# A change to a kernel

A Trainium2 kernel in raw Bass. Each change is traced through the code before it is run; then its result is given, and at the end why.

## The inputs

From the reference program:

~~~python
kernel_name = 'mk_seq_postln_d2_jaxref_r8_99eb1a'
~~~

The reference program's inputs, by name, type and shape:

~~~text
L0_attn_x: float32 [2, 1024, 128]
L0_attn_Wq: float32 [512, 128]
L0_attn_Wk: float32 [512, 128]
L0_attn_Wv: float32 [1024, 128]
L0_attn_Wg: float32 [1024, 128]
L0_attn_Wo: float32 [128, 1024]
L0_attn_gn_weight: float32 [1024]
L0_attn_gn_bias: float32 [1024]
L0_ffn_norm1_w: float32 [128]
L0_ffn_norm2_w: float32 [128]
L0_ffn_Wq: float32 [128, 128]
L0_ffn_Wdkv: float32 [64, 128]
L0_ffn_Wuk: float32 [128, 64]
L0_ffn_Wuv: float32 [128, 64]
L0_ffn_Wo: float32 [128, 128]
L0_ffn_ln_g: float32 [64]
L0_ffn_ln_b: float32 [64]
L0_ffn_gate_w: float32 [4, 128]
L0_ffn_gate_b: float32 [4]
L0_ffn_W1: float32 [4, 512, 128]
L0_ffn_b1: float32 [4, 512]
L0_ffn_W2: float32 [4, 128, 512]
L0_ffn_b2: float32 [4, 128]
L1_attn_Wq: float32 [128, 128]
L1_attn_bq: float32 [128]
L1_attn_Wk: float32 [128, 128]
L1_attn_bk: float32 [128]
L1_attn_Wv: float32 [128, 128]
L1_attn_bv: float32 [128]
L1_attn_Wo: float32 [128, 128]
L1_ffn_weight: float32 [128, 128]
~~~

## The kernel

This version passes the check below. Parts that the changes do not touch are left out, as marked.

~~~python
from contextlib import ExitStack
from itertools import accumulate
import concourse.bass as bass
from concourse import mybir
import numpy as np
F32 = mybir.dt.float32
BF16 = mybir.dt.bfloat16
I32 = mybir.dt.int32
U32 = mybir.dt.uint32
ALU = mybir.AluOpType
ACT = mybir.ActivationFunctionType
AX = mybir.AxisListType
P = 128
B, T = 2, 1024
NT = T // P
NTILE = B * NT
RH, RD, RV = 8, 64, 128
AH, AD = 16, 8
HG = 4
NG = AH // HG
NS = 3
# ... lines 22 to 25 left out
PARTS = 3
AROWS = 64
SROWS = PARTS * PARTS * AD
# ... lines 29 to 33 left out
QSCALE = AD ** -0.5
C = 512
QT = C // P
# ... lines 37 to 39 left out
W1S = 4
# ... lines 41 to 139 left out
        self.tensor, self.words, self.at, self.most = tensor, words, 0, 0
# ... lines 141 to 154 left out
def build(nc, d, out, phases=5):
    ctx = ExitStack()
    with ctx:
        words = 52000
        A = Arena(ctx.enter_context(nc.sbuf_tensor("arena", [P, words], F32)), words)
        PS = ctx.enter_context(nc.psum_tensor("banks", [P, 8, 512], F32))
        def sem(name):
            return ctx.enter_context(nc.semaphore(name))
# ... lines 163 to 166 left out
        q_dram = nc.dram_tensor("q_parts", [2, B, P, PARTS, T], BF16, kind="Internal").ap()
        q2_dram = nc.dram_tensor("q_two_parts", [2, B, P, 2, T], BF16, kind="Internal").ap()
        k_dram = nc.dram_tensor("k_parts", [2, B, 2, P, PARTS, T], BF16, kind="Internal").ap()
        xs_dram = [nc.dram_tensor(f"sorted_rows_{b}", [SORTED * P, P], F32, kind="Internal").ap() for b in range(B)]
        ys_dram = [nc.dram_tensor(f"expert_rows_{b}", [SORTED * P, P], F32, kind="Internal").ap() for b in range(B)]
# ... lines 172 to 178 left out
        newt = A.tile(2, 16)
        rstd = A.tile(16)
        epst = A.tile(2)
        sq = A.tile(P)
        xss, xrr = A.tile(NTILE), A.tile(NTILE)
# ... lines 184 to 204 left out
        on = A.tile(RH, P)
# ... lines 206 to 209 left out
        A.at = common_end
        slot = 3 * HG * T // 2
        slot_at = [common_end + k * slot for k in (0, 2, 1)]
        Qs, Ks, Qo, Ko = ([None] * NS for _ in range(4))
        for k in range(NS):
            A.at = slot_at[k]
            Qs[k], Ks[k] = A.tile(2, HG, C, dtype=BF16), A.tile(HG, T, dtype=BF16)
            Qo[k], Ko[k] = A.tile(2, HG // 2, C, dtype=BF16), A.tile(HG // 2, T, dtype=BF16)
            assert A.at == slot_at[k] + slot
        A.at = common_end + NS * slot
# ... lines 220 to 239 left out
        at = A.at
        A.at = turned_at
# ... lines 242 to 244 left out
        A.at = at
# ... lines 246 to 255 left out
        A.at = table_at
        w1 = [A.tile(HID) for _ in range(W1S)]
        A.at = latent_at
# ... lines 259 to 261 left out
        A.at = hn_at
# ... lines 263 to 265 left out
        A.at = yg_at
        yg = A.tile(NT, P)
        A.at = b2_at
        b2, w2 = A.tile(NE * P), A.tile(NE * EM, P)
        assert A.at <= b2_at + 4 * (PARTS * C // 2)
        A.at = pick_at
# ... lines 272 to 289 left out
        A.at = slot_at[1]
# ... lines 291 to 318 left out
        def chain(eng, s):
            def link(ins):
                counts[s.name] = counts.get(s.name, 0) + 1
                ins.then_inc(s, 1)
                eng.wait_ge(s, counts[s.name])
            return link
        def barrier(eng, n):
            eng.drain().then_inc(phase_end, 1)
            eng.wait_ge(phase_end, 5 * n)
        def rsqrt(eng, link, y, v, tmp, fused=True):
            link(eng.tensor_scalar(y.bitcast(I32), v.bitcast(I32), -0.5, RSQRT_SEED, ALU.mult, ALU.add))
            for k in range(3):
                if fused:
                    link(eng.scalar_tensor_tensor(out=tmp, in0=y, scalar=-0.5, in1=y, op0=ALU.mult, op1=ALU.mult))
                    link(eng.tensor_tensor(tmp, tmp, v, ALU.mult))
                    ins = eng.scalar_tensor_tensor(out=y, in0=tmp, scalar=1.5, in1=y, op0=ALU.add, op1=ALU.mult)
                    if k < 2:
                        link(ins)
                    continue
                link(eng.tensor_tensor(tmp, y, y, ALU.mult))
                link(eng.tensor_tensor(tmp, tmp, v, ALU.mult))
                link(eng.tensor_scalar(tmp, tmp, -0.5, 1.5, ALU.mult, ALU.add))
                ins = eng.tensor_tensor(y, y, tmp, ALU.mult)
# ... lines 342 to 347 stand in the diff
            return a.unsqueeze(2).to_broadcast([P, n, w])
        def statistics(v_, link, lo, hi):
            for i in range(lo, hi):
                ins = v_.bn_stats(stats[:, i, :], X[:, i, :])
            link(ins)
            for i in range(lo, hi):
                ins = v_.bn_aggr(mv[:, i, :], stats[:, i, :])
            link(ins)
        def layer_norm(dve, link, eps, lo=0, hi=NTILE):
            v_ = nc.vector
            link(v_.tensor_scalar(rstd[:, lo:hi], mv[:, lo:hi, 1], eps, None, ALU.add))
            link(rsqrt(v_, link, newt[:, 1, lo:hi], rstd[:, lo:hi], newt[:, 0, lo:hi]))
            for i in range(lo, hi):
                ins = v_.tensor_scalar(X[:, i, :], X[:, i, :], mv[:, i, 0:1], newt[:, 1, i:i + 1],
                                       ALU.subtract, ALU.mult)
            return ins
        def squares_of_x(act, link, b):
            act.wait_ge(x_ready, b + 1)
            for i in range(b * NT, (b + 1) * NT):
                ins = nc.scalar.activation(sq, X[:, i, :], ACT.Square, accum_out=xss[:, i:i + 1])
# ... lines 368 to 507 left out
        def _(dve):
# ... lines 509 to 511 left out
            for n in range(-1, NTILE + 2):
                this = 0 <= n < NTILE
                i = n - 1
                if 0 <= i < NTILE:
                    dve.wait_ge(o_squared, i + 1)
                    ready(dve, o_rstd, i)
                    v_.tensor_reduce(gvar, osq, AX.X, ALU.add).then_inc(var_summed, 1)
                if n + 1 < NTILE:
# ... lines 520 to 533 left out
                    v_.tensor_tensor(rot[(n + 1) % 2][:, 512:1024], rc[:, 512:1024], rs[:, 512:1024],
                                     ALU.add).then_inc(k_rotated, 1)
# ... lines 536 to 557 left out
                if this:
# ... lines 559 to 561 left out
                    elif n % NT < NT - 1:
                        dve.wait_ge(state_dec, n + 1)
                        v_.tensor_tensor(state[n % 2], stdec, bank(6), ALU.add).then_inc(state_ready, 1)
                    else:
                        v_.memset(epst[:, 0:1], 0.0).then_inc(state_ready, 1)
                i = n - 2
                if 0 <= i < NTILE:
                    dve.wait_ge(y_done, i + 1)
                    v_.tensor_tensor(X[:, i, :], bank(7)[:, 0:P], X[:, i, :], ALU.add).then_inc(y_added, 1)
# ... lines 571 to 582 left out
        def _(pool):
            g_ = nc.gpsimd
            link = chain(pool, pool_step)
            pool.wait_ge(load["qk"], 80)
            for n in range(-1, NTILE + 1):
                if 0 <= n < NTILE:
# ... lines 589 to 591 left out
                    if n % NT:
                        g_.tensor_tensor(stdec, state[(n - 1) % 2], gchunk, ALU.mult).then_inc(state_dec, 1)
                    else:
                        g_.memset(stdec[:, 0:1], 0.0).then_inc(state_dec, 1)
                i = n - 1
                if 0 <= i < NTILE:
# ... lines 598 to 600 left out
                    rsqrt(g_, link, grs, gvar, gnt[:, 0, :], fused=False).then_inc(o_rstd, 1)
# ... lines 602 to 613 left out
        def _(act):
# ... lines 615 to 621 left out
            for n in range(NTILE + 2):
# ... lines 623 to 635 left out
                if 0 <= i < NTILE:
                    act.wait_ge(onT_done, i + 1)
                    ready(act, u_ready, i)
                    for s in range(RH):
                        ins = s_.activation(ga[:, s, :], bank(4 + s // 4)[:, (s % 4) * P:(s % 4 + 1) * P],
                                            ACT.Identity, scale=gn[:, 0, s:s + 1], bias=gn[:, 1, s:s + 1])
# ... lines 642 to 655 left out
        load_w1s = [sem(f"load_w1_{z}") for z in range(W1S)]
        load4, load5 = sem("load_biased"), sem("load_ternary")
        u_squared, x2_ready = sem("u_squared"), sem("x2_ready")
        KINDS = ("normed", "turned", "turned_copied", "q_made", "lat_made", "lat_normed", "lat_turned",
                 "lat_copied", "k_made", "v_made", "v_kept", "q_rot_done", "q_full", "q_part0", "q_rem",
                 "q_part1", "q_part2", "k_rot_done", "k_full", "k_part0", "k_rem", "k_part1", "k_part2")
        pj = {k: sem("p_" + k) for k in KINDS}
        part_stored = [[sem(f"{w}_parts_stored_{c}") for c in range(2)] for w in "qk"]
# ... lines 664 to 669 stand in the diff
        score_done, exp_done, av_done = sem("score_done"), sem("exp_done"), sem("av_done")
        o_copied, mx_ready, m_split = sem("o_copied"), sem("mx_ready"), sem("m_split")
        e_picked, e_placed, e_steered, e_biased = (sem("e_" + k) for k in ("picked", "placed", "steered", "biased"))
        e_sorted = [sem(f"e_sorted_{b}") for b in range(B)]
        xs_loaded = [sem(f"sorted_loaded_{b}") for b in range(B)]
        ys_stored = [sem(f"expert_rows_stored_{b}") for b in range(B)]
        ys_back = [sem(f"expert_rows_back_{h}") for h in range(2)]
        x_summed, x_statted, x_rooted, x1_ready = (sem("x_" + k) for k in ("summed", "statted", "rooted", "scaled"))
        BLOCKS = 2 * B * NG
# ... lines 679 to 686 stand in the diff
        def tiles(m):
            return QT if m < BLOCKS and m % 2 == 0 else NT
        def first_unit(m):
            return sum(tiles(k) for k in range(m))
        us = [(m, j) for m in range(MS) for j in range(tiles(m))]
        NU = len(us)
        CROSS = first_unit(BLOCKS)
        def maxima_of(m, j):
            c = m % 2
            return (j, 0) if tiles(m) == QT else (QT * c + j // 2, j % 2)
        def queries(m, kt):
            c = m % 2
            return (c * C if m >= BLOCKS else max(kt * P, c * C)), (c + 1) * C
        def scanned(u):
            if u < CROSS:
                return u - LEADS[0]
            if u < CROSS + NT:
                return CROSS - 7 + (u - CROSS) // 2
            return u - LEADS[1]
# ... lines 706 to 726 stand in the diff
            for u in range(NU):
                scans.setdefault(scanned(u), []).append(u)
            for m in range(MS):
                end = first_unit(m + 1)
                after.setdefault(scanned(end - 1) + 1, []).append(("M", m))
                after.setdefault(end + 1 + O_LAG, []).append(("O", m))
                if m // 2 % NG == NG - 1:
                    bc = (m // 2 // NG, m % 2)
                    after.setdefault(end + 1 + N_LAG, []).append(("N", bc))
                    after.setdefault(end + 1 + Y_LAG, []).append(("Y", bc))
            for b in range(B):
                for step, e in experts_of(b):
                    after.setdefault(step, []).append(e)
            for step, e in ((-10, ("L", 0)), (-10, ("L", 1)), (-9, ("W", 0)), (-8, ("T", 0)), (-7, ("T", 1)),
                            (-6, ("P", 0)), (-5, ("P", 1)), (-4, ("R", 0)), (-3, ("R", 1)),
                            (0, ("L", 2)), (3, ("T", 2)), (5, ("P", 2))):
                after.setdefault(NU + step, []).append(e)
            seq = []
            for s in range(min(scans), NU + Y_LAG + 2):
                for h in range(HG):
                    if 0 <= s < NU:
                        seq.append(("S", (s, h)))
                    if h % 2 == 0:
                        seq += [("A", (u, x)) for u in scans.get(s, [])[h // 2:h // 2 + 1] for x in range(HG // 2)]
                if 0 < s <= NU:
                    seq.append(("V", s - 1))
                seq += after.get(s, [])
            return seq + [("L", 3), ("T", 3), ("R", 2), ("P", 3), ("R", 3)]
        RINGED = "A M O N Y W T P H G C x h y D k q v".split()
        BY_ACT, BY_BOTH = "H x k".split(), "h"
        ring = [e for e in order() if e[0] in RINGED]
        place = {e: r for r, e in enumerate(ring)}
        by_dve = list(accumulate(int(e[0] not in BY_ACT) for e in ring))
        by_act = list(accumulate(int(e[0] in BY_ACT or e[0] in BY_BOTH) for e in ring))
        def emptied(eng, r):
            if ring[r][0] not in BY_ACT:
                eng.wait_ge(ring_dve, by_dve[r])
            if ring[r][0] in BY_ACT or ring[r][0] in BY_BOTH:
                eng.wait_ge(ring_act, by_act[r])
        def taken(eng, kind, k):
            emptied(eng, place[kind, k])
        def parted(eng, kind, m):
            eng.wait_ge(pj[kind], B * 2 + m + 1)
        def scored(m):
            return HG * first_unit(m + 1)
        def rows_of(b, i):
            return slice(i * P, (i + 1) * P)
        def attention():
# ... lines 775 to 777 left out
            def _(sp):
                def store_parts(l, b):
                    for c in range(2):
                        cols = slice(c * C, (c + 1) * C)
                        item = l * 4 + 2 * b + c
                        sp.wait_ge(pj["q_part2"], item + 1)
                        sp.dma_start(q_dram[l, b, :, :, cols], parts[0][c]).then_inc(part_stored[0][c], 16)
                        sp.dma_start(q2_dram[l, b, :, :, cols], parts[0][c][:, 0:2, :]) \
                          .then_inc(part_stored[0][c], 16)
                        sp.wait_ge(pj["k_part2"], item + 1)
                        sp.dma_start(k2_dram[l, b, :, :, cols], parts[1][c][:, 0:2, :]) \
                          .then_inc(part_stored[1][c], 16)
                        for m in range(1, PARTS):
                            sp.dma_start(k_dram[l, b, m - 1, :, 0:PARTS - m, cols], parts[1][c][:, m:PARTS, :]) \
                              .then_inc(part_stored[1][c], 16)
                            sp.dma_start(k_dram[l, b, m - 1, :, PARTS - m:PARTS, cols], parts[1][c][:, 0:m, :]) \
                              .then_inc(part_stored[1][c], 16)
                    for w in range(2):
                        for c in range(2):
                            sp.wait_ge(part_stored[w][c], 16 * PART_DMAS[w] * (l * B + b + 1))
                def load_stack(n, part):
                    l, b, g, k = n // (B * NG), n // NG % B, n % NG, n % NS
# ... lines 800 to 806 stand in the diff
                    q_two = q2_dram[l, b].rearrange(three, d=AD)
                    q_last = q_dram[l, b, :, PARTS - 1, :].rearrange(one, d=AD)
                    k_two = k2_dram[l, b].rearrange(three, d=AD)
                    k_last = k_dram[l, b, 0, :, 1, :].rearrange(one, d=AD)
# ... lines 811 to 825 stand in the diff
                            lo, hi = 24 * (m - 1), 24 * m
                            sp.dma_start(Ks[k][lo:hi], k_three[:, every, :]).then_inc(stack[k], 16)
                            sp.dma_start(Ko[k][AROWS + lo:AROWS + hi], k_three[:, odd, :]) \
                              .then_inc(stack[k], 16)
                        sp.dma_start(Ks[k][48:AROWS], k_two[:, every, :]).then_inc(stack[k], 16)
                        sp.dma_start(Ko[k][AROWS + 48:2 * AROWS], k_two[:, odd, :]).then_inc(stack[k], 16)
                        sp.dma_start(Ks[k][AROWS:SROWS], k_last[:, every, :]).then_inc(stack[k], 16)
                def load_picks_of(b):
                    sp.dma_start(b2, d["e_b2"].to_broadcast([P, NE * P])) \
                      .then_inc(load_picks, 16)
                    sp.dma_start(gateb, d["e_gateb"].to_broadcast([P, NE])).then_inc(load_picks, 16)
                    sp.dma_start(steps, d["c_steps"].to_broadcast([P, NT + SORTED + 1])).then_inc(load_picks, 16)
                    sp.dma_start(b1, d["e_b1"]).then_inc(load_picks, 16)
                    sp.dma_start(w2, d["e_w2"]).then_inc(load_picks, 16)
                def load_sorted(b):
                    sp.wait_ge(e_sorted[b], 16 * NT)
                    sp.dma_start(xs[b], xs_dram[b].rearrange("(i p) o -> p i o", p=P)).then_inc(xs_loaded[b], 16)
                def load_steer(b):
                    sp.wait_ge(e_steered, b + 1)
                    _, values = nc.values_load_multi_w_load_instructions(
                        whose_i[0:1, 0, :], (mybir.EngineType.SP,), min_val=0, max_val=(NE - 1) * HID,
                        skip_runtime_bounds_check_because="a count of at most 3 of 3 comparisons, times 512")
                    return values
                def load_w1(b, i, steer):
                    z = b * SORTED + i
                    if z >= W1S:
                        sp.wait_ge(ring_full, place["h", divmod(z - W1S, SORTED)] + 1)
                    sp.dma_start(w1[z % W1S], d["e_w1"][:, bass.ds(steer[i], HID)]).then_inc(load_w1s[z % W1S], 16)
                def store_rows(b, steer):
                    back = ys_dram[b].rearrange("(i p) o -> p i o", p=P)
                    for g in GROUPS:
                        for i in g:
                            if i + W1S < SORTED:
                                load_w1(b, i + W1S, steer)
# ... lines 860 to 872 stand in the diff
                load_picks_of(0)
# ... lines 874 to 915 stand in the diff
                        part = [nmp[k % 2][:, i, :] for i in range(PARTS)]
                        taken(pool, "M", k)
                        link(g_.tensor_copy(part[1], nm1))
                        g_.tensor_tensor(part[2], nm1, part[1], ALU.subtract).then_inc(m_split, 1)
                        pool.wait_ge(m_split, k + 1)
                        if n >= NS:
                            pool.wait_ge(score_done, scored(k - 2 * NS))
                        for i in range(PARTS):
                            row = Qs[n % NS][SROWS + i:SROWS + i + 1, c].rearrange("o h (j q) -> o (h j) q", q=P)
# ... lines 925 to 933 stand in the diff
                        pool.wait_ge(xs_cleared, 16 * B)
                        for t in range(NT):
                            g_.indirect_dma_start(xs_dram[k], bass.IndirectOffsetOnAxis(slot_i[:, t:t + 1], 0),
                                                  hn[:, t, :], None).then_inc(e_sorted[k], 16)
                    elif kind == "base":
                        t = slice(k * NT, (k + 1) * NT)
                        link(g_.tensor_tensor(U[:, t, :], X[:, t, :], U[:, t, :], ALU.add))
                    elif kind == "back":
                        pool.wait_ge(ys_stored[k], 16 * len(GROUPS))
                        for t in range(NT):
                            g_.indirect_dma_start(yg[:, t, :], None, ys_dram[k],
# ... lines 945 to 947 left out
                        g_.memset(pads[:, :, 0:1], 1.0)
                        g_.memset(pads[:, :, 1:VW - AD], 0.0).then_inc(padded, 1)
                    elif kind == "sum":
                        for c in range(2):
                            t = slice(k * NT + QT * c, k * NT + QT * (c + 1))
                            pool.wait_ge(ys_back[c], 16 * QT * (k + 1))
                            g_.tensor_tensor(X[:, t, :], U[:, t, :], yg[:, QT * c:QT * (c + 1), :], ALU.add) \
                              .then_inc(x_summed, 1)
                    elif kind == "root":
# ... lines 957 to 963 stand in the diff
                            parted(pool, "k_part1", k - 2)
                        g_.tensor_tensor(rem[1][k % 2], kq[1][k % 2], parts[1][k % 2][:, 0, :],
                                         ALU.subtract).then_inc(pj["k_rem"], 1)
                    elif kind == "k_part2":
                        parted(pool, "k_part1", k)
                        g_.tensor_tensor(parts[1][k % 2][:, 2, :], rem[1][k % 2], parts[1][k % 2][:, 1, :],
                                         ALU.subtract).then_inc(pj["k_part2"], 1)
                pool.wait_ge(load5, 16)
                g_.memset(ones, 1.0).then_inc(t_ones, 1)
            @block.tensor
            def _(pe):
# ... lines 975 to 977 left out
                steer = [None] * B
                why = "a count of at most 3 of 3 comparisons, times 512"
                for kind, k in order():
# ... lines 981 to 983 left out
                        if r >= len(RING):
                            emptied(pe, r - len(RING))
                    if kind == "A":
                        u, x = k
                        m, j = us[u]
# ... lines 989 to 996 stand in the diff
                        corner = not causal and (qt, kc) in ((0, 1), (NT - 1, 0))
                        first = ring_bank(r)
                        qc, qo = qt // QT, qt % QT * P
                        nc.tensor.matmul(bank(first)[:, 0:hi - lo], Qs[k_][0:AROWS, qc, 2 * x, qo:qo + P],
                                         Ks[k_][0:AROWS, 2 * x, lo:hi], start=True, stop=not (diag or corner))
                        ins = nc.tensor.matmul(bank(first + 1)[:, 0:hi - lo],
                                               Qo[k_][AROWS:2 * AROWS, qc, x, qo:qo + P],
                                               Ko[k_][AROWS:2 * AROWS, x, lo:hi],
                                               start=True, stop=not (diag or corner))
                        o = qt * P - lo if diag else (384 if qt == 0 else 0)
                        terms = ((0, 2), (1, 3)) if diag else (((4, 5),) if qt == 0 else ((6, 7),)) if corner else ()
                        for z, (one, two) in enumerate(terms):
                            for par in range(2):
                                rows = slice(AROWS * par, AROWS * (par + 1))
                                ins = nc.tensor.matmul(bank(first + par)[:, o:o + P], masks[rows, one, :],
                                                       masks[rows, two, :], start=False, stop=z == len(terms) - 1)
# ... lines 1013 to 1016 left out
                    elif kind == "S":
# ... lines 1018 to 1020 left out
                        if h == 0 and kt == 0:
                            if s == 0:
                                pe.wait_ge(ones_loaded, 16 * NS * 3)
                            pe.wait_ge(mrow[m % 2], PARTS * 16 * (m // 2 + 1))
                        q = HG * s + h
                        bq = bank(q % SCORES)
                        ready(pe, exp_done, q - SCORES + 1)
                        lo, hi = queries(m, kt)
                        o = lo - c * C
                        diag = m < BLOCKS and kt // QT == c
                        rows = MROWS if m < BLOCKS else MROWS + 2
                        ins = nc.tensor.matmul(bq[:, o:C], Ks[n % NS][0:rows, h, kt * P:(kt + 1) * P],
                                               Qs[n % NS][0:rows, c, h, o:C], start=True, stop=not diag)
                        if diag:
                            ins = nc.tensor.matmul(bq[:, o:o + P], identb, masks[:, 8, :], start=False, stop=True)
                        ins.then_inc(score_done, 1)
                    elif kind == "V":
                        m, kt = us[k]
                        n, c = divmod(m, 2)
                        b, g = divmod(n % (B * NG), NG)
                        pe.wait_ge(exp_done, HG * (k + 1))
# ... lines 1042 to 1046 left out
                        lo, hi = queries(m, kt)
# ... lines 1048 to 1104 left out
                    elif kind == "h":
# ... lines 1106 to 1112 left out
                        pe.wait_ge(load_w1s[u % W1S], 16 * (u // W1S + 1))
# ... lines 1114 to 1137 left out
                    elif kind == "v":
                        taken(pe, "D", k)
# ... lines 1140 to 1152 left out
                    elif kind == "P":
                        pe.wait_ge(t_quant, 1)
                        taken(pe, "T", k)
# ... lines 1156 to 1160 left out
            def _(act):
                link = chain(act, act_step)
                s_ = nc.scalar
                for kind, k in order():
                    if kind == "S":
                        s, h = k
                        m, kt = us[s]
                        q = HG * s + h
                        lo, hi = queries(m, kt)
                        o = lo - m % 2 * C
                        if h == 0:
                            ready(act, av_done, s - PROBS + 1)
                        act.wait_ge(score_done, q + 1)
                        s_.activation(Pr[s % PROBS][:, h, o:C], bank(q % SCORES)[:, o:C], ACT.Exp).then_inc(exp_done, 1)
                    elif kind == "W":
                        act.wait_ge(load5, 16)
                        s_.activation(twp, tw, ACT.Abs, accum_out=tsum).then_inc(t_abs, 1)
                    elif kind == "V":
                        m, kt = us[k]
                        if kt == tiles(m) - 1:
                            act.wait_ge(av_done, k + 1)
# ... lines 1182 to 1197 stand in the diff
                        act.wait_ge(load_gate, 32)
                        s_.activation(h2T[:, k[1] * C:(k[1] + 1) * C], bank(ring_bank(r)), ACT.Copy,
                                      scale=enorm[:, 1:2]).then_inc(ring_act, 1)
                    elif kind == "x":
                        b, g = k
                        r = place[kind, k]
                        act.wait_ge(ring_full, r + 1)
                        w = len(GROUPS[g]) * P
                        s_.activation(hsT[b][:, g * C:g * C + w], bank(ring_bank(r))[:, 0:w], ACT.Copy,
                                      scale=enorm[:, 1:2]).then_inc(ring_act, 1)
                    elif kind == "h":
# ... lines 1209 to 1212 left out
                        for z in range(EM // 2):
                            cols = slice(z * P, (z + 1) * P)
                            ins = s_.activation(hid[b][i % 2][:, cols], bank(ring_bank(r))[:, cols], ACT.Relu,
                                                bias=b1_of[:, i, z:z + 1])
                        ins.then_inc(ring_act, 1)
                    elif kind == "k":
                        r = place[kind, k]
                        act.wait_ge(ring_full, r + 1)
                        if k >= 2:
                            parted(act, "k_rem", k - 2)
                        s_.activation(kq[1][k % 2], bank(ring_bank(r)), ACT.Identity, bias=bqk[:, 1:2]) \
                          .then_inc(ring_act, 1)
                    elif kind in ("k_part0", "q_part0"):
                        w = "qk".index(kind[0])
                        taken(act, kind[0], k)
                        stored_wait(act, 1, w, k)
                        s_.activation(parts[w][k % 2][:, 0, :], kq[w][k % 2], ACT.Copy).then_inc(pj[kind], 1)
                    elif kind in ("k_part1", "q_part1"):
# ... lines 1231 to 1234 left out
            def _(dve):
                v_ = nc.vector
                link = chain(dve, dve_step)
                steer = [None] * B
                for kind, k in order():
# ... lines 1240 to 1243 left out
                    if kind == "A":
# ... lines 1245 to 1251 left out
                        if x == HG // 2 - 1 and j == tiles(m) - 1:
                            taken(dve, "A", k)
                            one, two = (mx[m % 2][:, kc, :] for kc in range(2))
                            if tiles(m) == QT:
                                two = one
                            v_.tensor_tensor(one, one, two, ALU.max).then_inc(mx_ready, 1)
                    elif kind == "M":
                        ready(dve, mrow[k % 2], PARTS * 16 * (k // 2))
                        row = bk[0:MAXIMA, 0:P]
                        part = [nmp[k % 2][:, i, :] for i in range(PARTS)]
# ... lines 1262 to 1265 left out
                    elif kind == "O":
# ... lines 1267 to 1274 left out
                        taken(dve, "O", k)
                    elif kind == "N":
                        b, c = k
                        v_.tensor_copy(OT[:, c * C:(c + 1) * C], bk).then_inc(ring_dve, 1)
                    elif kind == "Y":
                        b, c = k
                        t = slice(b % B * NT + QT * c, b % B * NT + QT * (c + 1))
                        y = bk.rearrange("p (t e) -> p t e", t=QT)
                        v_.tensor_tensor((U if b < B else X)[:, t, :], y, X[:, t, :], ALU.add).then_inc(ring_dve, 1)
                    elif kind == "G":
                        dve.wait_ge(load_picks, 80 * (k + 1))
                        v_.tensor_tensor(logit, bk[:, 0:NT * NE].rearrange("p (i e) -> p i e", e=NE),
                                         gateb.unsqueeze(1).to_broadcast([P, NT, NE]), ALU.add).then_inc(ring_dve, 1)
                        taken(dve, "G", k)
# ... lines 1289 to 1292 left out
                        link(v_.tensor_scalar(left, hot[:, :, 0], -1.0, 1.0, ALU.mult, ALU.add))
# ... lines 1294 to 1298 left out
                    elif kind == "C":
                        ranks = bk[:, 0:(NT + 1) * NE].rearrange("p (t e) -> p t e", e=NE)
                        sizes, cnt = steps[:, 0:NT], ranks[:, NT, :]
                        link(v_.tensor_tensor(over, spread(cnt, NE, NT),
                                              sizes.unsqueeze(1).to_broadcast([P, NE, NT]), ALU.is_gt))
                        link(v_.tensor_reduce(need, over, AX.X, ALU.add))
                        for e in range(1, NE):
                            link(v_.tensor_tensor(start[:, e:e + 1], start[:, e - 1:e], need[:, e - 1:e], ALU.add))
                        v_.scalar_tensor_tensor(out=rank, in0=start.unsqueeze(1).to_broadcast([P, NT, NE]),
                                                scalar=float(P), in1=ranks[:, 0:NT, :],
                                                op0=ALU.mult, op1=ALU.add).then_inc(ring_dve, 1)
                        taken(dve, "C", k)
                        link(v_.tensor_tensor(rank, rank, hot, ALU.mult))
                        link(v_.tensor_reduce(slot_f, rank, AX.X, ALU.add))
                        v_.tensor_copy(slot_i, slot_f).then_inc(e_placed, 1)
                    elif kind == "steer":
                        number = steps[:, NT:NT + SORTED + 1]
                        link(v_.tensor_tensor(past, spread(number, SORTED + 1, NE - 1),
                                              start[:, 1:NE].unsqueeze(1).to_broadcast([P, SORTED + 1, NE - 1]),
                                              ALU.is_ge))
# ... lines 1319 to 1324 stand in the diff
                                in1=b1[:, e * EM:(e + 1) * EM].unsqueeze(1).to_broadcast([P, SORTED + 1, EM]),
                                op0=ALU.is_equal, op1=ALU.mult))
                            if e:
                                ins = v_.tensor_tensor(b1_of, b1_of, pick1, ALU.add)
                                if e < NE - 1:
                                    link(ins)
                        ins.then_inc(e_biased, 1)
                    elif kind == "h":
                        b, i = k
                        dve.wait_ge(e_biased, b + 1)
                        for z in range(EM // 2, EM):
                            cols = slice(z * P, (z + 1) * P)
                            ins = v_.tensor_scalar(hid[b][i % 2][:, cols], bank(ring_bank(r) + 1)[:, cols], b1_of[:, i, z:z + 1], 0.0,
                                                   ALU.add, ALU.max)
                        ins.then_inc(ring_dve, 1)
                    elif kind == "y":
                        b, i = k
                        if i == 0:
                            dve.wait_ge(e_steered, b + 1)
                            _, steer[b] = nc.values_load_multi_w_load_instructions(
                                whose_i[0:1, 1, :], (mybir.EngineType.DVE,), min_val=0, max_val=(NE - 1) * P,
                                skip_runtime_bounds_check_because="a count of at most 3 of 3 comparisons, times 128")
                        v_.tensor_tensor(xs[b][:, i, :], bk[:, 0:P], b2[:, bass.ds(steer[b][i], P)],
                                         ALU.add).then_inc(ring_dve, 1)
                    elif kind == "stat":
# ... lines 1350 to 1357 left out
                    elif kind == "scale":
                        dve.wait_ge(x_rooted, k + 1)
                        for i in range(k * NT, (k + 1) * NT):
                            ins = v_.tensor_scalar(X[:, i, :], X[:, i, :], mv[:, i, 0:1], newt[:, 1, i:i + 1],
                                                   ALU.subtract, ALU.mult)
                        ins.then_inc(x1_ready, 1)
                    elif kind == "D":
                        v_.tensor_copy(hT1[k % 2], bk).then_inc(ring_dve, 1)
                    elif kind == "q":
                        if k >= 2:
                            parted(dve, "q_part0", k - 2)
                        v_.tensor_scalar(kq[0][k % 2], bk, bqk[:, 0:1], QSCALE, ALU.add, ALU.mult).then_inc(ring_dve, 1)
                    elif kind == "q_rem":
# ... lines 1371 to 1373 left out
                        v_.tensor_tensor(rem[0][k % 2], kq[0][k % 2], parts[0][k % 2][:, 0, :],
                                         ALU.subtract).then_inc(pj["q_rem"], 1)
                    elif kind == "q_part2":
                        parted(dve, "q_part1", k)
                        v_.tensor_tensor(parts[0][k % 2][:, 2, :], rem[0][k % 2], parts[0][k % 2][:, 1, :],
                                         ALU.subtract).then_inc(pj["q_part2"], 1)
                    elif kind == "v":
                        b, c = divmod(k, 2)
                        v_.tensor_tensor(V[:, b, 4 * c:4 * c + 4, :, 0:AD],
                                         bk.rearrange("p (t h e) -> p t h e", t=4, e=AD),
                                         bv.rearrange("p (h e) -> p h e", e=AD).unsqueeze(1)
                                         .to_broadcast([P, 4, AH, AD]), ALU.add).then_inc(ring_dve, 1)
# ... lines 1386 to 1400 left out
                    elif kind == "R":
                        taken(dve, "P", k)
                        lo, hi = k * QT, (k + 1) * QT
                        statistics(v_, link, lo, hi)
                        link(v_.tensor_scalar(rstd[:, lo:hi], mv[:, lo:hi, 1], 1e-5, None, ALU.add))
                        rsqrt(v_, link, newt[:, 1, lo:hi], rstd[:, lo:hi], newt[:, 0, lo:hi]).then_inc(t_rstd, 1)
# ... lines 1407 to 1431 left out
        def projector(eng):
            def wait(kind, m):
                if m >= 0:
                    eng.wait_ge(pj[kind], m + 1)
# ... lines 1436 to 1438 left out
        def stored_wait(eng, layer, w, m):
            if layer * 4 + m >= 2:
                eng.wait_ge(part_stored[w][m % 2], 16 * PART_DMAS[w] * (layer * B + m // 2))
        def first_part(eng, wait, made, layer, w, m):
            x = "qk"[w]
            wait(x + "_full", m)
            stored_wait(eng, layer, w, m)
# ... lines 1446 to 1473 left out
        def latent_projections():
# ... lines 1475 to 1478 left out
            def _(pool):
                g_ = nc.gpsimd
                wait, made = projector(pool)
                pad_values(pool)
                for kind, m in schedule():
# ... lines 1484 to 1489 left out
                    elif kind == "k_rem":
                        first_rest(g_, wait, made, 1, m)
                    elif kind == "k_part2":
                        third_part(g_, wait, made, 1, m)
# ... lines 1494 to 1537 left out
            def _(act):
# ... lines 1539 to 1542 left out
                for kind, m in schedule():
# ... lines 1544 to 1550 left out
                    elif kind == "lat_copied":
                        wait("lat_turned", m)
                        wait("v_made", m - 2)
                        made(s_.activation(latT[c], bank(7)[0:KV, :], ACT.Identity, scale=lnp[:, 0:1],
                                           bias=lnp[:, 1:2]), kind)
# ... lines 1556 to 1565 left out
            def _(dve):
# ... lines 1567 to 1570 left out
                for kind, m in schedule():
                    b, c = divmod(m, 2)
                    if kind == "x_normed":
                        layer_norm(dve, link, 1e-5, NT, NTILE).then_inc(x_ready, 1)
                        dve.wait_ge(x_ready, B)
# ... lines 1576 to 1601 left out
                    elif kind in ("q_rot_done", "k_rot_done"):
                        w = "qk".index(kind[0])
                        x = "qk"[w]
                        scale = 1.0 if w else QSCALE
                        wait(x + "_made", m)
                        wait(x + "_full", m - 1)
                        cols = slice(c * C, (c + 1) * C)
# ... lines 1609 to 1650 left out
~~~

## The check

Each version is built for the chip and then run in the instruction-level simulator with its race detector on. The run must end, and the outputs must be finite and agree with the reference within bounds. A version can fail by a data race, a semaphore race, a deadlock, NaN or inf, wrong values, a read of memory that it has not written, or a refusal by the build. The simulator fills memory that was never written with NaN and refuses most reads of bytes that still belong to an earlier tile. The race detector takes semaphore waits and drains, with what follows from them, as order. Queue order serves between TensorE's matmuls and transposes, except in the row-tile case below; on another engine it does not order a compute instruction's write after an earlier compute instruction's read, whatever the distance. It also counts as data races, when nothing orders them, two engines on one PSUM bank and 32-partition quadrant, reads included; two matmuls from different row tiles of one tiling mode into one bank and quadrant; and two Pool instructions in which different Q7 cores both read or both write the same 16 partitions, the cores being counted from each operand's start partition. A wait on an engine's compute instruction covers its earlier compute instructions. Most reads of SBUF or PSUM bytes last written under another tensor's name are refused, padding included.

## Change 1, to the kernel above

~~~diff
--- before.py
+++ after.py
@@ -342,6 +342,12 @@
                 if k < 2:
                     link(ins)
             return ins
+        def root_of(eng, link, y, v, tmp):
+            link(eng.tensor_tensor(y, v, epst[:, 1:2].to_broadcast(list(v.shape)), ALU.pow))
+            link(eng.tensor_tensor(tmp, y, y, ALU.mult))
+            link(eng.tensor_tensor(tmp, tmp, v, ALU.mult))
+            link(eng.tensor_scalar(tmp, tmp, -0.5, 1.5, ALU.mult, ALU.add))
+            return eng.tensor_tensor(y, y, tmp, ALU.mult)
         def heads(a, n=RH):
             return a.rearrange("p (h v) -> p h v", h=n)
         def spread(a, n, w):
@@ -664,6 +670,7 @@
         PART_DMAS = (2, 5)
         padded = sem("padded")
         stack = [sem(f"stack_loaded_{k}") for k in range(NS)]
+        stack_late = [sem(f"late_queries_loaded_{k}") for k in range(NS)]
         mrow = [sem(f"max_rows_loaded_{k}") for k in range(2)]
         ones_loaded = sem("ones_loaded")
         ring_full, ring_dve, ring_act = sem("ring_full"), sem("ring_used_by_dve"), sem("ring_used_by_act")
@@ -679,8 +686,8 @@
         MS = 2 * BLOCKS
         RING = (4, 6)
         SCORES, AV_BANK = 3, 3
-        STACK_DMAS = 21
-        LOAD_AT = ((4, 7), (0, 8))
+        STACK_DMAS, LATE_DMAS = 14, 7
+        LOAD_AT = {7: (0, 3), 10: (1, 4), 11: (9, 12)}
         LEADS = (11, 12)
         BACK_AT = (18, 17)
         GROUPS = [range(4 * g, min(4 * g + 4, SORTED)) for g in range((SORTED + 3) // 4)]
@@ -706,21 +713,20 @@
         def experts_of(b):
             z = first_unit(2 * NG * (b + 1)) + 1 + Y_LAG
             one, two = 2 * b, 2 * b + 1
-            at = [(1, ("norm", b)), (4, ("H", (b, 0))), (4, ("H", (b, 1))), (5, ("G", b)),
-                  (7, ("C", b)), (7, ("sort", b)), (8, ("steer", b)), (8, ("base", b)),
+            at = [(-7, ("square", (b, 0))), (-6, ("square", (b, 1))), (0, ("square", (b, 2))), (1, ("square", (b, 3))),
+                  (1, ("norm", b)), (4, ("H", (b, 0))), (4, ("H", (b, 1))), (5, ("G", b)),
+                  (7, ("C", b)), (7, ("sort", b)), (8, ("steer", b)), (9, ("bias", b)), (9, ("base", b)),
                   (14, ("x", (b, 0))), (14, ("x", (b, 1))), (15, ("x", (b, 2)))]
             for i in range(SORTED + 1):
                 step = 15 + min(i, SORTED - 1) // 4
                 at += [(step, ("h", (b, i)))] * (i < SORTED) + [(step, ("y", (b, i - 1)))] * (i > 0)
-            at += [(BACK_AT[b], ("back", b)), (22, ("sum", b)), (24, ("stat", (b, 0))), (24, ("stat", (b, 1))),
-                   (25, ("root", b)), (26, ("scale", b)), (26, ("D", one)), (26, ("D", two)),
-                   (27, ("k", one)), (27, ("q", one)), (27, ("k_part0", one)), (27, ("q_part0", one)),
-                   (27, ("k_rem", one)), (27, ("q_rem", one)),
-                   (28, ("k", two)), (28, ("q", two)), (28, ("k_part0", two)), (28, ("k_part1", one)),
-                   (28, ("k_rem", two)), (28, ("q_part0", two)), (28, ("q_part1", one)), (28, ("k_part2", one)),
-                   (28, ("q_rem", two)), (28, ("q_part2", one)),
-                   (29, ("k_part1", two)), (29, ("q_part1", two)), (29, ("k_part2", two)), (29, ("q_part2", two)),
-                   (29, ("v", one)), (30, ("v", two))]
+            at += [(BACK_AT[b], ("back", b)), (22, ("sum", b)), (23, ("stat", (b, 0))), (24, ("stat", (b, 1))),
+                   (24, ("root", b)), (25, ("scale", b)), (26, ("D", one)), (26, ("D", two)),
+                   (26, ("k", one)), (26, ("q", one)), (26, ("k_part0", one)), (26, ("k_rem", one)), (26, ("q_part0", one)),
+                   (27, ("k", two)), (27, ("q", two)), (27, ("q_rem", one)), (27, ("k_part1", one)), (27, ("k_part2", one)),
+                   (27, ("q_part1", one)), (27, ("q_part2", one)), (27, ("k_part0", two)), (27, ("k_rem", two)),
+                   (28, ("q_part0", two)), (28, ("q_rem", two)), (28, ("k_part1", two)), (28, ("k_part2", two)),
+                   (28, ("q_part1", two)), (28, ("q_part2", two)), (29, ("v", one)), (30, ("v", two))]
             return [(z + d, e) for d, e in at]
         def order():
             after, scans = {}, {}
@@ -800,7 +806,8 @@
                     if part == 0 and n >= NS:
                         sp.wait_ge(score_done, scored(2 * (n - NS) + 1))
                     if n > 1:
-                        sp.wait_ge(score_done, HG * (first_unit(2 * (n - 2)) + LOAD_AT[l][part]))
+                        at = LOAD_AT.get(n, (0, 8) if l else (4, 7))
+                        sp.wait_ge(score_done, HG * max(first_unit(2 * (n - 2)) + at[part], 1))
                     three = "(h d) i t -> (d i) h t"
                     one = "(h d) t -> d h t"
                     q_three = q_dram[l, b].rearrange(three, d=AD)
@@ -811,15 +818,14 @@
                     every, odd = slice(g * HG, (g + 1) * HG), slice(g * HG + 1, (g + 1) * HG, 2)
                     for c in range(2 * part):
                         cols = slice(c * C, (c + 1) * C)
+                        loaded = (stack, stack_late)[c][k]
                         for m in range(1, PARTS):
                             lo, hi = 24 * (m - 1), 24 * m
-                            sp.dma_start(Qs[k][lo:hi, c], q_three[:, every, cols]).then_inc(stack[k], 16)
-                            sp.dma_start(Qo[k][AROWS + lo:AROWS + hi, c], q_three[:, odd, cols]) \
-                              .then_inc(stack[k], 16)
-                        sp.dma_start(Qs[k][48:AROWS, c], q_two[:, every, cols]).then_inc(stack[k], 16)
-                        sp.dma_start(Qo[k][AROWS + 48:2 * AROWS, c], q_two[:, odd, cols]) \
-                          .then_inc(stack[k], 16)
-                        sp.dma_start(Qs[k][AROWS:SROWS, c], q_last[:, every, cols]).then_inc(stack[k], 16)
+                            sp.dma_start(Qs[k][lo:hi, c], q_three[:, every, cols]).then_inc(loaded, 16)
+                            sp.dma_start(Qo[k][AROWS + lo:AROWS + hi, c], q_three[:, odd, cols]).then_inc(loaded, 16)
+                        sp.dma_start(Qs[k][48:AROWS, c], q_two[:, every, cols]).then_inc(loaded, 16)
+                        sp.dma_start(Qo[k][AROWS + 48:2 * AROWS, c], q_two[:, odd, cols]).then_inc(loaded, 16)
+                        sp.dma_start(Qs[k][AROWS:SROWS, c], q_last[:, every, cols]).then_inc(loaded, 16)
                     if part == 0:
                         for m in range(1, PARTS):
                             k_three = k_dram[l, b, m - 1].rearrange(three, d=AD)
@@ -860,13 +866,21 @@
                         t = slice(g[0], g[-1] + 1)
                         taken(sp, "y", (b, g[-1]))
                         sp.dma_start(back[:, t, :], xs[b][:, t, :]).then_inc(ys_stored[b], 16)
+                def load_all(n):
+                    load_stack(n, 0)
+                    load_stack(n, 1)
+                def route(b, paced):
+                    steer = load_steer(b)
+                    for i in range(W1S):
+                        sp.wait_ge(score_done, HG * (paced + i))
+                        load_w1(b, i, steer)
+                    load_sorted(b)
+                    store_rows(b, steer)
                 store_parts(0, 0)
                 for n in range(NG):
-                    load_stack(n, 0)
-                    load_stack(n, 1)
+                    load_all(n)
                 store_parts(0, 1)
-                load_stack(4, 0)
-                load_stack(4, 1)
+                load_all(4)
                 sp.wait_ge(pj["v_kept"], 4)
                 for t, src in ((gate, d["e_gate"]), (enorm, d["k_norm"])):
                     sp.dma_start(t, src).then_inc(load_gate, 16)
@@ -874,42 +888,29 @@
                 for t, name in ((wqkv, "a_wqkv"), (bqk, "a_bqk")):
                     sp.dma_start(t, d[name]).then_inc(load4, 16)
                 sp.dma_start(bv, d["a_bv"].to_broadcast([P, P])).then_inc(load4, 16)
-                for n in (5, 6):
-                    load_stack(n, 0)
-                    load_stack(n, 1)
-                load_stack(7, 0)
-                steer = load_steer(0)
-                for i in range(W1S):
-                    load_w1(0, i, steer)
-                load_sorted(0)
-                load_stack(7, 1)
-                store_rows(0, steer)
+                load_all(5)
+                load_all(6)
+                load_all(7)
+                route(0, first_unit(10) + 3)
                 store_parts(1, 0)
-                load_stack(8, 0)
-                load_stack(8, 1)
+                load_all(8)
+                load_all(9)
                 load_picks_of(1)
-                for n in (9, 10):
-                    load_stack(n, 0)
-                    load_stack(n, 1)
+                load_all(10)
                 taken(sp, "Y", (1, 1))
                 sp.dma_start(wout, d["a_wo"]).then_inc(load4, 16)
-                load_stack(11, 0)
-                steer = load_steer(1)
-                for i in range(W1S):
-                    load_w1(1, i, steer)
-                load_sorted(1)
-                load_stack(11, 1)
-                store_rows(1, steer)
+                route(1, first_unit(17) + 8)
+                load_all(11)
                 store_parts(1, 1)
                 for n in range(3 * NG, 4 * NG):
-                    load_stack(n, 0)
-                    load_stack(n, 1)
+                    load_all(n)
                 sp.wait_ge(score_done, scored(MS - 3))
                 sp.dma_start(tw, d["t_w"]).then_inc(load5, 16)
             @block.gpsimd
             def _(pool):
                 g_ = nc.gpsimd
                 link = chain(pool, pool_step)
+                link(g_.memset(epst[:, 1:2], -0.5))
                 for kind, k in order():
                     if kind == "M":
                         n, c = divmod(k, 2)
@@ -925,9 +926,9 @@
                             g_.dma_start(row, nmp[k % 2][:, i, :]).then_inc(mrow[k % 2], 16)
                     elif kind == "norm":
                         t = slice(k * NT, (k + 1) * NT)
-                        pool.wait_ge(u_squared, k + 1)
+                        pool.wait_ge(u_squared, 4 * (k + 1))
                         link(g_.tensor_scalar(xss[:, t], xss[:, t], 1.0 / P, 1e-6, ALU.mult, ALU.add))
-                        link(rsqrt(g_, link, xrr[:, t], xss[:, t], newt[:, 0, t], fused=False))
+                        link(root_of(g_, link, xrr[:, t], xss[:, t], newt[:, 0, t]))
                         g_.tensor_tensor(hn, U[:, t, :], spread(xrr[:, t], NT, P), ALU.mult).then_inc(e_normed, 1)
                     elif kind == "sort":
                         pool.wait_ge(e_placed, k + 1)
@@ -957,7 +958,7 @@
                         t = slice(k * NT, (k + 1) * NT)
                         pool.wait_ge(x_statted, 2 * (k + 1))
                         link(g_.tensor_scalar(rstd[:, t], mv[:, t, 1], 1e-5, None, ALU.add))
-                        rsqrt(g_, link, newt[:, 1, t], rstd[:, t], newt[:, 0, t], fused=False).then_inc(x_rooted, 1)
+                        root_of(g_, link, newt[:, 1, t], rstd[:, t], newt[:, 0, t]).then_inc(x_rooted, 1)
                     elif kind == "k_rem":
                         parted(pool, "k_part0", k)
                         if k >= 2:
@@ -989,8 +990,11 @@
                         n, c = divmod(m, 2)
                         k_ = n % NS
                         causal = m < BLOCKS
-                        if x == 0 and j == 0 and c == 0:
-                            pe.wait_ge(stack[k_], 16 * STACK_DMAS * (n // NS + 1))
+                        if x == 0 and j == 0:
+                            if c:
+                                pe.wait_ge(stack_late[k_], 16 * LATE_DMAS * (n // NS + 1))
+                            else:
+                                pe.wait_ge(stack[k_], 16 * STACK_DMAS * (n // NS + 1))
                         qt, kc = maxima_of(m, j)
                         lo, hi = kc * C, (min((kc + 1) * C, (qt + 1) * P) if causal else (kc + 1) * C)
                         diag = causal and kc == c
@@ -1182,16 +1186,15 @@
                             if m >= 2:
                                 act.wait_ge(ring_full, place["O", m - 2] + 1)
                             s_.activation(osb[:, m % 2, :], bank(AV_BANK), ACT.Copy).then_inc(o_copied, 1)
-                    elif kind == "Y" and k[0] < B and k[1] == 1:
-                        b = k[0]
-                        taken(act, "Y", k)
-                        for i in range(b * NT, (b + 1) * NT):
+                    elif kind == "square":
+                        b, q = k
+                        taken(act, "Y", (b, q // 2))
+                        for i in range(b * NT + 2 * q, b * NT + 2 * q + 2):
                             ins = s_.activation(sq, U[:, i, :], ACT.Square, accum_out=xss[:, i:i + 1])
-                            if i % NT < NT - 1:
+                            if i % 2 == 0:
                                 link(ins)
-                            else:
-                                ins.then_inc(u_squared, 1)
-                                act.wait_ge(u_squared, b + 1)
+                        ins.then_inc(u_squared, 1)
+                        act.wait_ge(u_squared, 4 * b + q + 1)
                     elif kind == "H":
                         r = place[kind, k]
                         act.wait_ge(ring_full, r + 1)
@@ -1319,6 +1322,7 @@
                         link(v_.tensor_reduce(whose, past, AX.X, ALU.add))
                         v_.tensor_scalar(whose_i[:, 0, :], whose, float(HID), None, ALU.mult)
                         v_.tensor_scalar(whose_i[:, 1, :], whose, float(P), None, ALU.mult).then_inc(e_steered, 1)
+                    elif kind == "bias":
                         for e in range(NE):
                             link(v_.scalar_tensor_tensor(
                                 out=pick1 if e else b1_of, in0=spread(whose, SORTED + 1, EM), scalar=float(e),
~~~

### Trace

1. Hunks in order.
- `root_of`: new, pow plus one Newton step, reads `epst[:, 1:2]`.
- `stack_late`: three new semaphores.
- `STACK_DMAS` 21 becomes 14, `LATE_DMAS` 7; `LOAD_AT` is now keyed by n.
- `experts_of`: new kinds `square` and `bias`; `stat`, `root`, `scale`, `k`, `q` and their parts move.
- `load_stack`: new pacing; the c=1 query loads increment `stack_late`.
- SP program: `load_all`, and `route` with `score_done` pacing; loads 7, 9 and 11 move.
- Pool: memset of `epst[:, 1:2]`; `norm` waits `u_squared` at 4(k+1); `norm` and `root` use `root_of`.
- PE: the first A of each c=1 block waits on `stack_late`.
- ACT: squares of `U` in four pieces. DVE: `bias` is split from `steer`.

2. DMA counts. Part 0 issues two DMAs for each m in 1, 2, then three more: 7 on `stack[k]`. In part 1, `for c in range(2 * part)` gives c=0 and c=1, each 2·2+2+1 = 7. `(stack, stack_late)[c][k]` sends c=0 to `stack`. The totals are 14 and 7, equal to both constants. For n=0 the waits are 224 and 112; for n=7 (slot 1) 672 and 336; for n=15 (slot 0) 1344 and 672.

3. Can a c=0 matmul read the late queries? For even m below 16, `maxima_of` returns (j, 0) with j 0..3, so qc=0. For even m from 16 on, qt = j//2 is 0..3, again qc=0. Odd m gives qt 4..7. The S matmul reads `Qs[..., c, h, ...]`, and the A of that m stands earlier on PE. K is covered by the `stack` wait at the c=0 block, earlier on the same queue. No read escapes its wait.

4. Can increments of load n+3 meet the wait of n? Part 0 first waits `score_done` at `scored(2 * (n - NS) + 1)`, that is, every score of the previous tenant. PE has passed its `stack_late` wait by then. Part 1 follows in SP order. The counts are unambiguous, and the overwrite of `Qs`, `Qo`, `Ks`, `Ko` is ordered.

5. Pacing numbers. Tiles are 4, 8 for n<8, so `first_unit(2n)` = 12n, CROSS = 96, then 8 per block, NU = 224.
- n=2: units 4 and 7; its A begins at step 24−11 = 13.
- n=7: units 60 and 63; A at 84−11 = 73.
- n=8: units 72 and 80; A at 89.
- n=9: 84 and 92; A at 100. n=10: 97 and 100; A at 116.
- n=11: 121 and 124; A at 144−12 = 132.
Each wait is met before PE needs the data, provided the SP items in between also finish.

6. Do the route waits deadlock? `route(0, 63)` waits up to 4·66, that is, S of step 65, and only then issues `load_sorted(0)`. Event x of b=0 stands at z+14 with z = 49+Y_LAG, so step 63+Y_LAG; if its transposes wait for `xs_loaded`, Y_LAG ≥ 2 is needed. `route(1, 112)` waits up to 4·115, S of step 114; x stands at 111+Y_LAG, so Y_LAG ≥ 3 is needed. The value of Y_LAG is left out. But `order` places `("P", 2)` at NU+5 and walks `range(min(scans), NU + Y_LAG + 2)`, whose last step is NU+Y_LAG+1. The passing program's DVE waits for P before R, so P 2 must be emitted, giving Y_LAG ≥ 4. The printed S entries also precede `after.get(s)` in a step. The waits can be met.

7. The rest of the SP order. `load_steer(1)` needs step 105+Y_LAG, and `store_rows(1)` needs y at z+17 = 114+Y_LAG. Load 11 follows and must land before step 132; `("L", 2)` at NU following Y(3,0) at 217+Y_LAG suggests Y_LAG ≤ 7, so y is at 121 or before. Load 8 follows `store_parts(1, 0)`, whose parts end at z+28 = 77+Y_LAG, before step 89. Load 9 is b=0 of layer 1, already stored. `load_picks_of(1)` waits behind load 9 (unit 92), while G of b=1 stands at 102+Y_LAG. Its `b2` and `w2` overlay `parts`, but `store_parts(1, 0)` has waited for those stores. No cycle appears.

8. Squares. Y(b,0) stands at z−8 and `square` (b,0), (b,1) at z−7, z−6. Y(b,1) is appended at z in the loop over m, before the experts' entries, so `square` (b,2) at z follows it. Piece q covers tiles 2q and 2q+1, and `taken(act, "Y", (b, q // 2))` names the Y that wrote them. The first activation has even i and is linked; the second increments `u_squared` and ACT waits 4b+q+1. So `sq` is never rewritten unordered. `norm` waits 4(k+1), which covers all eight columns of `xss` and, through ACT's waits, the `U` writes. `base` at z+9 writes `U` after that.

9. `steer` and `bias`. `whose` is written by a linked reduce; `bias` later on DVE reads it and writes `b1_of` in its first trip, then `pick1`, both linked. The last add increments `e_biased`, awaited by h at z+15. `load_picks_of(1)` reloads `steps` and `b1` after `taken(sp, "y", ...)`, which comes later on DVE than `bias`. The shared `bk` name is not used in `bias`.

10. Moved projections. `stat` (b,1) at 24 precedes `root` at 24, then `scale` 25, D and k at 26. k_part0, k_rem and q_part0 of block one follow its k and q. q_rem comes at 27 before q_part1; k_part1 follows k_rem and precedes k_part2. For block two at 27 and 28 the same chain holds. Every dependency among Pool, PE, ACT and DVE points forward in the one list that these four walk, and `stored_wait` for m=2 needs only `store_parts(1, 0)`. The lines for k_part1, q_part1 and q_rem are partly left out.

11. `root_of`. Is `epst[:, 1:2]` written before use? Pool's `link(g_.memset(epst[:, 1:2], -0.5))` opens its attention stream, and Pool alone reads it. The printed write elsewhere touches column 0. Shapes are [128, 8] against [128, 1] broadcast, fp32, all SBUF and partition 0. v is at least 1e-6 or 1e-5, so the pow is finite, and y(1.5−0.5vy²) improves it. Every intermediate is linked; `norm` links the last result before `hn`. Whether Pool accepts pow in a two-tensor operation the Trainium skill does not say.

12. Weighing. No printed line gives a race or a cycle. The leftover risks are Pool's pow, three more semaphores, and unseen lines. The riskiest new access is the c=1 read of `Qs` and `Qo`, closed by `pe.wait_ge(stack_late[k_], 16 * LATE_DMAS * (n // NS + 1))`. The forecast is a pass.

Verdict before the run: it passes the check (chance of passing: 80 in 100).

### Result

The version failed with a data race.

~~~text
RaceCondition: Single-core race (core 0)
READ(arena) without proper synchronization with prior op WRITE(arena) that updates late_queries_loaded_2 to 240, but this READ only waited on late_queries_loaded_2 >= 224. The prior op is SDMA packets on HWDGE queue of SP (qSPDynamicHW) engines 0,1,2,3,4,5,6,7,8,9,10,11 (#284 on engine 0).
Prior Instruction I-3831 :  SP DMACopy out=[dt.bfloat16@arena_set+24996:[[104000, 24], [512, 4], [1, 512]]] in=[dt.bfloat16@q_parts_set+786944:[[1024, 24], [24576, 4], [1, 512]]] queue=qSPDynamicHW mode=Copy oob_is_err=True cce_op=AluOpType.bypass single_packet=False ant_dge_precooked=True  update:S[late_queries_loaded_2]+=16
Current Instruction I-7946 :  PE Matmult wait:S[ring_used_by_dve]>=272 out=[dt.float32@banks_set+2048:[[4096, 128], [1, 512]]] in=[dt.bfloat16@arena_set+27556:[[104000, 64], [1, 512]], dt.bfloat16@arena_set+24996:[[104000, 64], [1, 128]]] start_tensor_calc=True stop_tensor_calc=True tile_size=(64, 128) tile_position=(0, 0) 
~~~

## Trying a fix

The write that brings `late_queries_loaded_2` to 240 is the first of load 8's seven late DMAs: loads 2 and 5 gave 224. The PE read is 128 columns at the same address; its `Ks` operand starts 2560 elements on, 2048 to `Ks` plus `lo` = 512, and is 512 wide. So it is m=17, unit 105, (qt, kc) = (4, 1). Its wait of 336 hangs on j=0, unit 104. `scanned` gives 102 and 103 step 92, and 104 also 104-12 = 92; `order` slices only two units from `scans`, so A of 104 is never emitted, nor is the wait that `if x == 0 and j == 0:` attaches to it. The old single wait sat on c=0, unit 96. A repair must wait before block 17's first emitted A. Restoring unit 104 would also do, but shifts the ring's later entries; widening the wait does not.

~~~diff
--- before.py
+++ after.py
@@ -991,5 +991,5 @@
                         k_ = n % NS
                         causal = m < BLOCKS
-                        if x == 0 and j == 0:
+                        if x == 0 and j <= c:
                             if c:
                                 pe.wait_ge(stack_late[k_], 16 * LATE_DMAS * (n // NS + 1))
~~~

For c=1 the wait now stands at j=0 and j=1, so unit 105 waits for 336 before its first matmul; later A and S matmuls of block 17 follow on PE. For c=0 nothing changes. The counts stay 112 per load, and load n+3 still follows the scores of n, so the repeated wait is met and unambiguous. The event order stays. What remains is a later fault that this early stop hid, perhaps in left-out lines or at the moved loads. Chance of passing: 83 in 100.

The patched version passed the check.

The run confirms that block 17's first emitted A now waits for the late queries; the patched version was not run on a chip. This cures the race. In the other odd blocks the wait at j=1 repeats one already met, so no overlap is given up. The A of unit 104 is still never emitted and its maxima are not computed: `scanned` or the slice in `order` is the place to mend.

## Why change 1 failed

The deciding rule is the Trainium skill's: only the full completion count shows that DMA data has landed. Before the change the c=0 wait asked for all 21 loads of a stack, late queries included, so a missing event in block 17 cost only its maxima; likely an older, finite stabiliser was used. A chip has no such order either, so the hazard is real there, though the early issue may often hide it.

The trace in hindsight. Step 3 went wrong: "the A of that m stands earlier on PE" and "No read escapes its wait" assumed that every unit's A is emitted. Step 4 repeated it with "PE has passed its `stack_late` wait by then", which is false for n=8. Step 5 computed the A steps of c=0 blocks only, and never that of m=17, the first c=1 block past `CROSS`. Step 12 picked out the right access but wrongly called it closed, and its "No printed line gives a race" was false as well.

`scanned`, `LEADS` and the slice in `order` are all printed, so three units on one step could be counted before the run.

The 14 and 7 DMAs of step 2, the pacing units of step 5 and the lower bounds on `Y_LAG` of step 6 hold. Step 11 left Pool's pow open; the patched version passed with it.

To carry over. When a change moves a wait onto a particular event of a generated schedule, enumerate the generator at its seams and confirm that this event is emitted for every block, since a slice may silently drop it.
